# A change to a kernel

A Trainium2 kernel in raw Bass. Each change is traced through the code before it is run; then its result is given, and at the end why.

## The inputs

From the reference program:

~~~python
kernel_name = 'mk_decoder_preln_d1_seqx_r4_1d4873'
~~~

The reference program's inputs, by name, type and shape:

~~~text
x: float32 [8, 256, 256]
ctx_1024: float32 [8, 256, 256]
L0_attn_W_K: float32 [256, 256]
L0_attn_W_V: float32 [256, 256]
L0_attn_W1: float32 [64, 256]
L0_attn_W2: float32 [256, 64]
L0_attn_m1: float32 [64, 256]
L0_attn_m2: float32 [256, 64]
L0_xattn_Wq: float32 [256, 256]
L0_xattn_bq: float32 [256]
L0_xattn_Wk: float32 [256, 256]
L0_xattn_bk: float32 [256]
L0_xattn_Wv: float32 [256, 256]
L0_xattn_bv: float32 [256]
L0_ffn_Wqkv: float32 [6, 256, 3072]
L0_ffn_q_scale: float32 [6, 64]
L0_ffn_k_scale: float32 [6, 64]
L0_ffn_Wo: float32 [6, 1024, 256]
L0_ffn_ln_g: float32 [6, 256]
L0_ffn_ln_b: float32 [6, 256]
L0_ffn_W1: float32 [6, 256, 1364]
L0_ffn_b1: float32 [6, 1364]
L0_ffn_W2: float32 [6, 682, 256]
L0_ffn_b2: float32 [6, 256]
~~~

## The kernel

This version passes the check below. Parts that the changes do not touch are left out, as marked.

~~~python
import concourse.bass as bass
from concourse import mybir
from contextlib import ExitStack
FP32 = mybir.dt.float32
FP32R = mybir.dt.float32r
ALU = mybir.AluOpType
ACT = mybir.ActivationFunctionType
AXIS_X = mybir.AxisListType.X
P = 128
BATCH, TOKENS, DIM = 8, 256, 256
TILES = TOKENS // P
HALVES = DIM // P
MEMORY = 64
DEPTH, HEADS, HEAD_DIM, WINDOW = 6, 16, 64, 64
INNER = HEADS * HEAD_DIM
FFN = int(DIM * 4 * 2 / 3)
FFN_TILES = (FFN + P - 1) // P
FFN_REST = FFN - (FFN_TILES - 1) * P
# ... lines 19 to 23 left out
PAIRS = HEADS // 2
GROUPS = 2
GROUP_HEADS = HEADS // GROUPS
GROUP = GROUP_HEADS * HEAD_DIM
W1_COLS = 2 * FFN + FFN_TILES * P - FFN
BAND = TILES * P
# ... lines 30 to 32 left out
WIDE_FILLS = 7
WEIGHT_PIECES = (6, 6, 4, 3, 3, 3)
# ... lines 35 to 40 stand in the diff
    2: [("unit", 1, 3), ("rotate", 1, 2), ("turn", 1, 0)],
    3: [("rotate", 1, 3), ("project_out", 0), ("turn", 1, 1)],
# ... lines 43 to 49 left out
    11: [("value", 0), ("rotate", 0, 3), ("turn", 0, 1), ("unit", 0, 4), ("low", 0)],
    12: [("value", 1), ("down", 0), ("turn", 0, 2), ("low", 1)],
    13: [("value", 2), ("down", 1), ("turn", 0, 3), ("low", 2)],
# ... lines 53 to 64 stand in the diff
for _tick in range(HEADS):
    for _item in SCHEDULE[_tick]:
# ... lines 67 to 69 left out
def wait(eng, semaphore, value):
    if not isinstance(value, int) or value > 0:
        eng.wait_ge(semaphore, value)
def wait_apart(eng, semaphore, value, passed):
    eng.wait_ge(semaphore, value)
# ... lines 75 to 85 stand in the diff
        if isinstance(self.n, int) and HEADS * self.n + t - lag < 0:
            return None
        if not self.attend and t >= lag:
            return None
        return HEADS * self.n + t - lag
    def dense(self, t):
        for item in SCHEDULE[t]:
            kind = item[0]
            if kind in ("unit", "rotate", "turn"):
                if (self.late if item[1] else self.early):
                    yield item
            elif kind == "input":
                if self.early:
# ... lines 99 to 114 stand in the diff
                  switch="ffn", next_batch=1, ffn_batch=BATCH - 1))
    last = DEPTH - 1
    with eng.Fori(1, BATCH - 1) as b:
        slot(Slot(last * BATCH + b, last, next_batch=b + 1, ffn_batch=b - 1))
# ... lines 119 to 125 stand in the diff
        self.D = D
        self.qkv = two("w_qkv", [P, HALVES, 3, GROUPS, GROUP])
        self.out = two("w_out", [P, PAIRS, DIM])
        self.up = two("w_up", [P, HALVES, W1_COLS])
# ... lines 130 to 143 stand in the diff
        if blk < 2:
            return [[(s[:, k, c], self.qkv[0][:, k, c, blk, :], self.qkv[1][:, k, c, blk, :])] for k in range(HALVES) for c in range(3)]
        if blk == 2:
            return [[(s[:, k:k + 2], self.out[0][:, k:k + 2], self.out[1][:, k:k + 2])] for k in range(0, PAIRS, 2)]
        if blk < 5:
            pieces = []
            for a in range(0, FFN, 2 * P):
                b = min(a + 2 * P, FFN)
                at = FFN if blk == 3 else 0
                pieces.append([(s[:, :, a:b], self.up[0][:, :, at + a:at + b], self.up[1][:, :, at + a:at + b])])
            return pieces
# ... lines 155 to 188 stand in the diff
            return ctx.enter_context(nc.sbuf_tensor(name, shape, dt))
        def sem(name):
            return ctx.enter_context(nc.semaphore(name))
# ... lines 192 to 246 left out
        def _(sp):
            for k in range(QUAD):
                sp.dma_start(x[k][:], as_tiles(D["x"][k])).then_inc(x_in[0], 16)
            sp.dma_start(T["ident"][:], D["ident"]).then_inc(weights_in, 16)
            sp.dma_start(T["mask"][:], D["mask"]).then_inc(weights_in, 16)
            for dst, src in ((wk_mem, "mem_wk"), (w1t_mem, "mem_w1t"), (wq, "cross_wq"), (wk, "cross_wk"), (wv, "cross_wv")):
                sp.dma_start(dst[:], D[src].rearrange("(k p) n -> p k n", p=P)).then_inc(weights_in, 16)
            sp.dma_start(w2t_mem[:], D["mem_w2t"]).then_inc(weights_in, 16)
            sp.dma_start(bqk[:], D["cross_bqk"]).then_inc(weights_in, 16)
            sp.dma_start(bv[:], D["cross_bv"].broadcast_to([P, DIM])).then_inc(weights_in, 16)
            def load_context(k):
                sp.dma_start(ctxT[k % QUAD][:], D["ctxT"][k].rearrange("(k p) t -> p k t", p=P)).then_inc(ctx_in, 16)
            for k in range(QUAD):
                load_context(k)
# ... lines 261 to 273 stand in the diff
                    sp.dma_start(as_tiles(D["x2"][k]), x[k][:]).then_inc(x2_stored, 16)
                for j in range(QUAD):
                    k = i * QUAD + j
                    sp.wait_ge(normed, ln_index(i, 2, j) + 1)
                    sp.dma_start(as_tiles(D["y"][k]), y[j][:]).then_inc(y_stored, 16)
            sp.wait_ge(x2_stored, BATCH * 16)
            sp.wait_ge(y_stored, BATCH * 16)
# ... lines 281 to 355 left out
        def _(act):
            for i in range(QUADS):
                for j in range(QUAD):
# ... lines 359 to 365 stand in the diff
                for j in range(QUAD):
                    act.wait_ge(kv_ready, i * (2 * QUAD) + j + 1)
# ... lines 368 to 370 left out
                    last.then_inc(k_out, 1)
                for j in range(QUAD):
# ... lines 373 to 379 stand in the diff
                        act.wait_ge(y_stored, i * (16 * QUAD))
                    for m in range(HALVES):
                        last = act.activation(qT[j][:, m, :], bank[j][0][:, m, :], ACT.Identity, bias=bqk[:, m:m + 1])
                    last.then_inc(q_out, 1)
                for j in range(QUAD):
                    act.wait_ge(shift, i * QUAD + j + 1)
                    for t in range(TILES):
                        last = act.activation(pr[j][:, t, :], bank[j][1][:, t, :], ACT.Exp, bias=nb[j][:, t:t + 1],
# ... lines 388 to 394 stand in the diff
        @block.gpsimd
        def _(pool):
# ... lines 397 to 400 left out
            for i, s in LN_ORDER:
                for j in range(QUAD):
                    k = ln_index(i, s, j)
                    wait_apart(pool, moments, k + 1, passed)
                    pool.tensor_scalar(mv[j][:, :, 1], mv[j][:, :, 1], EPS, None, ALU.add).then_inc(pool_step, 1)
                    pool.wait_ge(pool_step, k + 2)
# ... lines 407 to 413 stand in the diff
            dve.tensor_copy(hidden_w[:], bank[0][1][:, :, 0:MEMORY]).then_inc(folded, 1)
# ... lines 415 to 434 left out
            for i in range(QUADS):
# ... lines 436 to 445 left out
                for j in range(QUAD):
# ... lines 447 to 450 left out
                    dve.tensor_scalar(nb[j][:], mx[j][:], -(DIM ** -0.5), None, ALU.mult).then_inc(shift, 1)
# ... lines 452 to 465 left out
def layers(nc, T, D, W):
    with ExitStack() as ctx:
        def sb(name, shape, dt=FP32):
            return ctx.enter_context(nc.sbuf_tensor(name, shape, dt))
        def sem(name):
            return ctx.enter_context(nc.semaphore(name))
        w_qkv, w_out, w_up, w_down = W.qkv, W.out, W.up, W.down
# ... lines 473 to 501 left out
        project = [ctx.enter_context(nc.psum_tensor(f"project{i}", [P, GROUP], FP32)) for i in range(2)]
        score = [ctx.enter_context(nc.psum_tensor(f"score{i}", [P, GROUP], FP32)) for i in range(2)]
        turned = ctx.enter_context(nc.psum_tensor("turned", [P, GROUP], FP32))
# ... lines 505 to 511 stand in the diff
        filled, act_read, dve_read = sem("filled"), sem("act_read"), sem("dve_read")
# ... lines 513 to 518 left out
        attn_projected, acc_read, shifted = sem("attn_projected"), sem("acc_read"), sem("shifted")
        ln_stated, ln_moments, ln_root, ln_done = sem("ln_stated"), sem("ln_moments"), sem("ln_root"), sem("ln_done")
        ln_floor = sem("ln_floor")
        wide_filled, wide_read = sem("wide_filled"), sem("wide_read")
        xn_high, xn_low = sem("xn_high"), sem("xn_low")
        h_high, h_low, h_used, res_ready = sem("h_high"), sem("h_low"), sem("h_used"), sem("res_ready")
# ... lines 525 to 532 left out
        def turn_fill(m, g, u):
# ... lines 534 to 544 stand in the diff
                wait(sp, parts_ready, layer * (BATCH * ROTATIONS))
                sp.dma_start(tables[:], D["rope"]).then_inc(tables_loaded, 16)
            def load_scales(layer):
                wait(sp, tables_built, layer)
                sp.dma_start(qk_scales[:], D["qk_scales"][layer].rearrange("(a b c) -> a b c", a=2, b=2).unsqueeze(0)
                             .broadcast_to([P, 2, 2, HEAD_DIM // 2])).then_inc(scales_loaded, 16)
            def load_mid(m, g):
                sp.wait_ge(act_read, unit_fill(m, g, 5))
                cols = slice(g * GROUP, (g + 1) * GROUP)
                sp.dma_start(v_mid[0:WINDOW, cols], v[WINDOW:P, 0, cols]).then_inc(mid_loaded, 16)
                sp.dma_start(v_mid[WINDOW:P, cols], v[0:WINDOW, 1, cols]).then_inc(mid_loaded, 16)
            def load_params(layer):
# ... lines 557 to 562 stand in the diff
                if s.early:
                    wait(sp, filled, n * FILLS + 2)
                    sp.dma_start(y_in[:], as_tiles(D["y"][s.next_batch])).then_inc(y_loaded, 16)
                if isinstance(n, int) and n == -1:
                    load_tables(0)
                    load_scales(0)
                    load_params(0)
# ... lines 570 to 575 stand in the diff
                    wait(sp, acc_read, f * 2 + 1 + 1)
                    if s.last:
                        sp.wait_ge(res_ready, f)
                    else:
                        wait(sp, xn_low, f + 1)
                    sp.dma_start(xn[1:SHIFT_WIDE + 1, :, P:DIM], res[0:SHIFT_WIDE, :, P:DIM]).then_inc(shifted, 16)
                    sp.dma_start(xn[SHIFT_WIDE + 1:P, :, P:DIM], res[SHIFT_WIDE:P - 1, :, P:DIM]).then_inc(shifted, 16)
                    sp.dma_start(xn[0:1, 1, P:DIM], res[P - 1:P, 0, P:DIM]).then_inc(shifted, 16)
# ... lines 584 to 610 stand in the diff
            PASSES = ((0, 0), (1, 0), (0, 1))
            def bank_free(x, m):
# ... lines 613 to 618 left out
                wait(pe, act_read, step * FILLS + y)
                if y <= DVE_READS:
                    wait(pe, dve_read, step * DVE_READS + y)
            def dense(s, item):
                n, kind = s.n, item[0]
# ... lines 624 to 632 left out
                elif kind == "unit":
                    g, u = item[1:]
# ... lines 635 to 641 stand in the diff
                    x = 2 + 10 * g + UNIT_AT[g][u]
# ... lines 643 to 648 left out
                elif kind == "turn":
# ... lines 650 to 655 left out
                    for p in range(4):
                        cols = slice(p * P, (p + 1) * P)
                        if u % 2:
                            last = pe.transpose(bank[:, cols], with_cos[:, u, cols], ident[:])
                        else:
                            pe.matmul(bank[:, cols], with_cos[:, u, cols], ident[:], start=True, stop=False, is_transpose=True)
                            last = pe.matmul(bank[:, cols], with_sin[:, u, cols], ident[:], start=False, stop=True, is_transpose=True)
                    last.then_inc(filled, 1)
# ... lines 664 to 670 stand in the diff
                        for a, w in PASSES:
                            last = pe.matmul(acc[:, t, :], oT[a][:, p, t * P:(t + 1) * P], w_out[w][:, p, :],
                                             start=(p == 0 and (a, w) == PASSES[0]), stop=(p == PAIRS - 1 and (a, w) == PASSES[-1]))
                    if t == TILES - 1:
                        last.then_inc(attn_projected, 1)
                elif kind == "norm_turn":
                    pe.wait_ge(ln_done, f + 1)
                    wait(pe, wide_read, f * WIDE_FILLS + 1)
# ... lines 679 to 681 left out
                    last.then_inc(wide_filled, 1)
                elif kind in ("gate", "value"):
# ... lines 684 to 691 stand in the diff
                        for h in range(HALVES):
                            for a, w in PASSES:
                                last = pe.matmul(wide[:, k, :], w_up[w][:, h, col:col + P], xnT[a][:, h, :],
                                                 start=(h == 0 and (a, w) == PASSES[0]), stop=(h == HALVES - 1 and (a, w) == PASSES[-1]))
                    last.then_inc(wide_filled, 1)
# ... lines 697 to 703 stand in the diff
                        j = 2 * i + k
                        rows = P if j < FFN_TILES - 1 else FFN_REST
# ... lines 706 to 710 left out
                    last.then_inc(h_used, 1)
            def pair_scores(s, t, H):
# ... lines 713 to 715 left out
                wait(pe, scores_masked, H)
                sides = [slice(HEAD_DIM * side, HEAD_DIM * side + HEAD_DIM) for side in range(2)]
                pe.sem_inc(passed, 1)
# ... lines 719 to 725 left out
            def turn_pair(t, H):
                pe.wait_ge(probs_scaled, H + 1)
                wait(pe, probsT_copied, H - 1)
# ... lines 729 to 733 left out
            def pair_mix(n, t, H, Q):
# ... lines 735 to 738 left out
                wait(pe, out_split, Q)
# ... lines 740 to 743 left out
                for o, cols, pT in sides:
                    pe.matmul(o[:, P:P + WINDOW], v_mid[:, cols], pT[:, P:P + WINDOW], start=True, stop=True)
                for o, cols, pT in sides:
# ... lines 747 to 752 stand in the diff
                        pair_scores(s, t, s.head(t, 0))
                    if t % 2 == 0 and s.head(t, 4) is not None:
                        pair_mix(s.n, (t - 4) % HEADS, s.head(t, 4), s.n * PAIRS + (t - 4) // 2)
                    if t % 2 == 1 and s.head(t, 2) is not None:
                        turn_pair((t - 2) % HEADS, s.head(t, 2))
                    for item in s.dense(t):
                        dense(s, item)
            pe.sem_inc(h_used, 1)
            run_slots(pe, slot)
        @block.scalar
        def _(act):
            def dense(s, item):
                n, kind = s.n, item[0]
                f = n - 1
                if kind == "input":
                    m = n + 1
                    for h in range(HALVES):
                        act.wait_ge(filled, m * FILLS + h + 1)
                        act.copy(xT[0][:, h, h:h + TOKENS], project[h][:, 0:TOKENS]).then_inc(act_read, 1)
                elif kind == "unit":
# ... lines 773 to 776 left out
                    if u < 4:
# ... lines 778 to 782 left out
                        act.copy(with_cos[:, u, :], bank[:]).then_inc(act_read, 1)
                    else:
                        wait(act, mixed, m * HEADS - HEADS + GROUP_HEADS * (g + 1) if not (isinstance(m, int) and m == 0) else 0)
                        act.copy(v[:, u - 4, g * GROUP:(g + 1) * GROUP], bank[:]).then_inc(act_read, 1)
                elif kind == "turn":
# ... lines 788 to 792 left out
                    dst = (kT if u % 2 else qT)[:, 4 * g:4 * g + 4, (u // 2) * P:(u // 2 + 1) * P]
                    act.copy(dst, bank[:].rearrange("p (a b) -> p a b", a=4)).then_inc(act_read, 1)
                elif kind == "norm_turn":
                    act.wait_ge(wide_filled, f * WIDE_FILLS + 1)
                    act.wait_ge(params_loaded, s.layer * 32 + 32)
                    at = 2 * FFN_TILES
# ... lines 799 to 804 left out
                elif kind == "gate":
                    i = item[1]
                    act.wait_ge(wide_filled, f * WIDE_FILLS + 2 + i)
                    if i == 0:
                        wait(act, h_low, f * 3 + 1)
# ... lines 810 to 814 left out
                elif kind == "value":
                    i = item[1]
                    act.wait_ge(wide_read, f * WIDE_FILLS + 5 + i + 1)
                    wait(act, h_used, f * 3 + i + 1)
                    if i < 2:
                        act.copy(hT[0][:], gates[:, 2 * i:2 * i + 2, :]).then_inc(h_high, 1)
                    else:
                        act.copy(hT[0][:, 0, :], gates[:, 4, :])
                        act.copy(hT[0][0:FFN_REST, 1, :], gates[0:FFN_REST, 5, :]).then_inc(h_high, 1)
            def slot(s):
                if isinstance(s.n, int) and s.n == -1:
                    act.wait_ge(cleared, 2)
                for t in range(HEADS):
                    H = s.head(t, 2)
                    if H is not None and t % 2 == 1:
                        act.wait_ge(probs_turned, H + 1)
                        wait(act, mixed, H - 1)
                        act.copy(probsT[:].rearrange("p a b -> p (a b)"), turned[:]).then_inc(probsT_copied, 2)
                    H = s.head(t, 4)
                    if H is not None and t % 2 == 0:
                        pair = ((t - 4) % HEADS) // 2
                        act.wait_ge(mixed, H + 2)
                        if pair == 0:
                            wait(act, attn_projected, s.n)
                        act.copy(oT[0][:, pair, :], mix[:, pair % 2, :]).then_inc(out_high, 1)
                    H = s.head(t, 0)
                    if H is not None:
                        act.wait_ge(scores_masked, H + 1)
                        for i in range(TILES):
                            cols = slice(i * P, (i + 1) * P)
                            last = act.activation(probs[:, t % 4, cols], probs[:, t % 4, cols], ACT.Exp,
                                                  bias=shift[:, t % 2, i:i + 1], scale=-1.0, accum_out=sums[:, t % 4, i:i + 1])
# ... lines 847 to 855 stand in the diff
            pool.memset(xn[0:1, 0, P:DIM], 0.0).then_inc(row_cleared, 1)
            for part in range(2):
                pool.memset(xT[part][:].bitcast(FP32), 0.0).then_inc(cleared, 1)
            def dense(s, item):
                n, kind = s.n, item[0]
                f = n - 1
                if kind == "rotate":
# ... lines 863 to 865 left out
                    if u % 2 == 0:
                        wait(pool, scores_masked, m * HEADS - HEADS + GROUP_HEADS * (g + 1) if not (isinstance(m, int) and m == 0) else 0)
# ... lines 868 to 884 left out
                elif kind == "norm_turn":
                    wait_apart(pool, xn_low, f + 1 + 1, passed)
                    if not s.last:
                        pool.memset(xn[0:1, 0, P:DIM], 0.0).then_inc(row_cleared, 1)
                    pool.wait_ge(params_loaded, s.layer * 32 + 32)
                    add = pool.tensor_tensor(res[:], res[:], b_down[:].unsqueeze(1).broadcast_to([P, TILES, DIM]), ALU.add)
                    if s.last:
                        add.then_inc(bias_added, 1)
                        pool.wait_ge(bias_added, s.ffn_batch + 1)
                        pool.wait_ge(x2_loaded, s.ffn_batch * 16 + 16)
                        add = pool.tensor_tensor(res[:], res[:], xn[:], ALU.add)
                        add.then_inc(x2_added, 1)
                        pool.wait_ge(x2_added, s.ffn_batch + 1)
                        pool.sem_inc(res_ready, 1)
                        pool.memset(xn[0:1, 0, P:DIM], 0.0).then_inc(row_cleared, 1)
                    else:
                        add.then_inc(res_ready, 1)
            def slot(s):
# ... lines 903 to 908 stand in the diff
            def build_tables(layer):
                dve.wait_ge(scales_loaded, layer * 16 + 16)
                dve.wait_ge(tables_loaded, layer * 16 + 16)
                for part in range(2):
                    scale = qk_scales[:, part].unsqueeze(1).broadcast_to([P, TILES, 2, HEAD_DIM // 2])
                    for k, sc in ((0, scale), (1, scale[:, :, ::-1, :])):
                        last = dve.tensor_tensor(tables[:, 2 * part + k].rearrange("p t (a b) -> p t a b", a=2),
                                                 tables[:, 2 * part + k].rearrange("p t (a b) -> p t a b", a=2), sc, ALU.mult)
                last.then_inc(tables_built, 1)
                dve.wait_ge(tables_built, layer + 1)
            def dense(s, item):
                n, kind = s.n, item[0]
                f = n - 1
                if kind == "input":
                    m = n + 1
                    for h in range(HALVES):
                        dve.wait_ge(act_read, m * FILLS + h + 1)
                        dve.tensor_tensor(xT[1][:, h, h:h + TOKENS], project[h][:, 0:TOKENS], xT[0][:, h, h:h + TOKENS].bitcast(FP32),
                                          ALU.subtract).then_inc(dve_read, 1)
                elif kind == "rotate":
# ... lines 929 to 935 left out
                    def table(k):
# ... lines 937 to 945 left out
                    dve.tensor_tensor(heads(with_cos[:, u, :]), heads(with_cos[:, u, :]), table(2 * c), ALU.mult).then_inc(parts_ready, 1)
# ... lines 947 to 984 left out
                elif kind == "low":
# ... lines 986 to 989 left out
                    else:
                        dve.tensor_tensor(hT[1][:, 0, :], gates[:, 4, :], hT[0][:, 0, :].bitcast(FP32), ALU.subtract)
                        dve.tensor_tensor(hT[1][0:FFN_REST, 1, :], gates[0:FFN_REST, 5, :], hT[0][0:FFN_REST, 1, :].bitcast(FP32),
                                          ALU.subtract).then_inc(h_low, 1)
                elif kind == "residual":
                    dve.wait_ge(h_used, f * 3 + 3 + 1)
                    dve.wait_ge(res_ready, f + 1)
                    dve.tensor_tensor(res[:], acc[:], res[:], ALU.add).then_inc(acc_read, 1)
            def slot(s):
                if isinstance(s.n, int) and s.n == -1:
                    build_tables(0)
                for t in range(HEADS):
                    h4 = (t - 1) % 4
                    before = s.head(t, 1)
                    if before is not None:
                        dve.wait_ge(exp_done, before + 1)
                        dve.reciprocal(inv_sums[:, h4, :], sums[:, h4, :]).then_inc(sums_inverted, 1)
                    H = s.head(t, 0)
                    if H is not None:
                        if t % GROUP_HEADS == 0:
                            dve.wait_ge(rotated, s.n * ROTATIONS + 4 * (t // GROUP_HEADS) + 4)
                        dve.wait_ge(scores_ready, H + 1)
                        wait(dve, probs_turned, H - 3)
                        dve.sem_inc(passed, 1)
                        for i, (a, b) in enumerate(((0, P), (P, BAND))):
                            last = dve.tensor_tensor_reduce(out=probs[:, t % 4, a:b], in0=score[t % 2][:, a:b], in1=mask[:, a:b],
                                                            scale=query_scale[:, i, t:t + 1], scalar=3e38, op0=ALU.add, op1=ALU.min,
                                                            accum_out=shift[:, t % 2, i:i + 1])
                        last.then_inc(scores_masked, 1)
                    if before is not None:
                        dve.wait_ge(sums_inverted, before + 1)
                        for i, (a, b) in enumerate(((0, P), (P, BAND))):
                            last = dve.tensor_scalar(probs[:, h4, a:b], probs[:, h4, a:b], inv_sums[:, h4, i:i + 1], None, ALU.mult)
                        last.then_inc(probs_scaled, 1)
                    if t % 2 == 0 and s.head(t, 4) is not None:
                        pair = ((t - 4) % HEADS) // 2
                        dve.wait_ge(out_high, s.n * PAIRS + (t - 4) // 2 + 1)
                        dve.tensor_tensor(oT[1][:, pair, :], mix[:, pair % 2, :], oT[0][:, pair, :].bitcast(FP32),
# ... lines 1028 to 1037 stand in the diff
def decoder_kernel(nc, D):
    with ExitStack() as ctx:
        T = {
            "ident": ctx.enter_context(nc.sbuf_tensor("ident", [P, P], FP32)),
            "mask": ctx.enter_context(nc.sbuf_tensor("mask", [P, BAND], FP32)),
            "half": ctx.enter_context(nc.sbuf_tensor("half", [P, GROUP_HEADS], FP32)),
        }
        W = Weights(nc, ctx, D)
# ... lines 1046 to 1068 left out
def kernel(**inputs):
# ... lines 1070 to 1072 left out
    a = {k: np.asarray(v) for k, v in inputs.items()}
    def columns(rows):
        tiles = (rows.shape[1] + P - 1) // P
# ... lines 1076 to 1081 stand in the diff
        "ctxT": a["ctx_1024"].transpose(0, 2, 1),
        "mem_wk": a["L0_attn_W_K"],
        "mem_w1t": a["L0_attn_W1"].T,
        "mem_w2t": a["L0_attn_W2"].T,
        "cross_wq": a["L0_xattn_Wq"],
        "cross_wk": a["L0_xattn_Wk"],
# ... lines 1088 to 1097 stand in the diff
        "qk_scales": np.concatenate([a["L0_ffn_q_scale"], a["L0_ffn_k_scale"]], axis=1),
    }
    arrays.update(shape_constants())
    arrays = {k: np.ascontiguousarray(v) for k, v in arrays.items()}
    nc = bacc.Bacc("TRN2", target_bir_lowering=False, num_devices=1)
# ... lines 1103 to 1108 stand in the diff
    r = run_bass_kernel_spmd(nc, [{f"in_{name}": v for name, v in arrays.items()}], core_ids=[0])
    return r.results[0]["out"]
~~~

## The check

Each version is built for the chip and then run in the instruction-level simulator with its race detector on. The run must end, and the outputs must be finite and agree with the reference within bounds. A version can fail by a data race, a semaphore race, a deadlock, NaN or inf, wrong values, a read of memory that it has not written, or a refusal by the build. The simulator fills memory that was never written with NaN and refuses most reads of bytes that still belong to an earlier tile. The race detector takes semaphore waits and drains, with what follows from them, as order. Queue order serves between TensorE's matmuls and transposes, except in the row-tile case below; on another engine it does not order a compute instruction's write after an earlier compute instruction's read, whatever the distance. It also counts as data races, when nothing orders them, two engines on one PSUM bank and 32-partition quadrant, reads included; two matmuls from different row tiles of one tiling mode into one bank and quadrant; and two Pool instructions in which different Q7 cores both read or both write the same 16 partitions, the cores being counted from each operand's start partition. A wait on an engine's compute instruction covers its earlier compute instructions. Most reads of SBUF or PSUM bytes last written under another tensor's name are refused, padding included.

## Change 1, to the kernel above

~~~diff
--- before.py
+++ after.py
@@ -35,6 +35,12 @@
 LAYER_PIECES = sum(WEIGHT_PIECES)
 PIECES_UPTO = [sum(WEIGHT_PIECES[:blk]) for blk in range(len(WEIGHT_PIECES) + 1)]
 WEIGHT_LOADS = (32, 64, 80, 112, 112, 144)
+LAYER_COLS = (HALVES * 3 * GROUP, HALVES * 3 * GROUP, PAIRS * DIM, HALVES * FFN, HALVES * FFN, FFN_TILES * DIM)
+COLS_UPTO = [sum(LAYER_COLS[:blk]) for blk in range(len(LAYER_COLS) + 1)]
+SLOT_CHUNKS, CHUNK_PIECES = 2, 2
+LAYER_CHUNKS = SLOT_CHUNKS * (BATCH - 2)
+CHUNK = COLS_UPTO[-1] // LAYER_CHUNKS
+PIECE = CHUNK // CHUNK_PIECES
 SCHEDULE = {
     0: [("unit", 1, 0)],
     1: [("rotate", 1, 0), ("unit", 1, 1), ("rotate", 1, 1), ("unit", 1, 2)],
@@ -53,12 +59,8 @@
     14: [("down", 2)],
     15: [("unit", 0, 5), ("residual",)],
 }
-SPLITS = {
-    "projections": {0: [(0, 0), (0, 1)], 3: [(0, 2), (0, 3)], 4: [(0, 4), (0, 5)],
-                    8: [(1, 0)], 9: [(1, 1)], 11: [(1, 2)], 12: [(1, 3)], 13: [(1, 4)], 14: [(1, 5)]},
-    "ffn": {7: [(2, 0), (2, 1)], 8: [(2, 2), (2, 3)], 11: [(3, 0), (3, 1)], 12: [(3, 2)], 13: [(4, 0), (4, 1)],
-            14: [(4, 2), (5, 0)], 15: [(5, 1), (5, 2)]},
-}
+SPLIT_HIGH = {3: [(0, 0), (0, 1)], 12: [(1, 0)], 13: [(1, 1)]}
+SPLIT_LOW = {4: [(0, 0), (0, 1)], 14: [(1, 0)], 15: [(1, 1)]}
 TABLES_TICK = 6
 SHIFT_WIDE = 112
 UNIT_AT, TRANSPOSE_AT = [{}, {}], [{}, {}]
@@ -75,11 +77,12 @@
     eng.sem_inc(passed, 1)
 class Slot:
     def __init__(self, n, layer=0, attend=True, ffn=True, late=True, early=True,
-                 late_layer=None, early_layer=None, switch=None, next_batch=None, ffn_batch=None):
+                 late_layer=None, early_layer=None, switch=None, next_batch=None, ffn_batch=None, chunk=None):
         self.n, self.layer, self.attend, self.ffn, self.late, self.early = n, layer, attend, ffn, late, early
         self.late_layer = layer if late_layer is None else late_layer
         self.early_layer = layer if early_layer is None else early_layer
         self.switch = switch
+        self.chunk = chunk
         self.last = isinstance(layer, int) and layer == DEPTH - 1
         self.next_batch, self.ffn_batch = next_batch, ffn_batch
     def head(self, t, lag):
@@ -99,16 +102,14 @@
                     yield item
             elif self.ffn:
                 yield item
-    def splits(self, t):
-        return SPLITS.get(self.switch, {}).get(t, [])
-def run_slots(eng, slot, before_layer=None):
+    def splits(self, table, t):
+        return table.get(t, []) if self.chunk is not None else []
+def run_slots(eng, slot):
     slot(Slot(-1, attend=False, ffn=False, late=False, next_batch=0))
     slot(Slot(0, ffn=False, next_batch=1))
     with eng.Fori(0, DEPTH - 1) as layer:
-        if before_layer:
-            before_layer(layer)
         with eng.Fori(1, BATCH - 1) as b:
-            slot(Slot(layer * BATCH + b, layer, next_batch=b + 1, ffn_batch=b - 1))
+            slot(Slot(layer * BATCH + b, layer, next_batch=b + 1, ffn_batch=b - 1, chunk=(b - 1) * SLOT_CHUNKS))
         slot(Slot(layer * BATCH + (BATCH - 1), layer, early_layer=layer + 1, switch="projections",
                   next_batch=0, ffn_batch=BATCH - 2))
         slot(Slot(layer * BATCH + BATCH, layer, late_layer=layer + 1, early_layer=layer + 1,
@@ -119,7 +120,7 @@
     slot(Slot(STEPS - 1, last, early=False, ffn_batch=BATCH - 2))
     slot(Slot(STEPS, last, attend=False, late=False, early=False, ffn_batch=BATCH - 1))
 class Weights:
-    STAGING = HALVES * 3 * GROUP
+    STAGING = (SLOT_CHUNKS + 1) * CHUNK
     def __init__(self, nc, ctx, D):
         def two(name, shape):
             return [ctx.enter_context(nc.sbuf_tensor(f"{name}{part}", shape, FP32R)) for part in range(2)]
@@ -130,14 +131,18 @@
         self.down = two("w_down", [P, FFN_TILES, DIM])
         self.staging = ctx.enter_context(nc.sbuf_tensor("staging", [P, self.STAGING], FP32))
         self.loaded, self.high, self.low = (ctx.enter_context(nc.semaphore(name)) for name in ("w_loaded", "w_high", "w_low"))
+        self.raw_loaded, self.chunk_high, self.chunk_low = (ctx.enter_context(nc.semaphore(name))
+                                                            for name in ("raw_loaded", "chunk_high", "chunk_low"))
+        self.chunk_stored = ctx.enter_context(nc.semaphore("chunk_stored"))
+        self.fetched = [ctx.enter_context(nc.semaphore(f"w_fetched{blk}")) for blk in range(len(LAYER_COLS))]
     def staged(self, blk):
         if blk < 2:
-            return self.staging[:].rearrange("p (k c n) -> p k c n", k=HALVES, c=3)
+            return self.staging[:, 0:HALVES * 3 * GROUP].rearrange("p (k c n) -> p k c n", k=HALVES, c=3)
         if blk == 2:
             return self.staging[:, 0:PAIRS * DIM].rearrange("p (k n) -> p k n", k=PAIRS)
         if blk == 5:
             return self.staging[:, 0:FFN_TILES * DIM].rearrange("p (k n) -> p k n", k=FFN_TILES)
-        at = 0 if blk == 3 else self.STAGING - HALVES * FFN
+        at = 0 if blk == 3 else HALVES * 3 * GROUP - HALVES * FFN
         return self.staging[:, at:at + HALVES * FFN].rearrange("p (k n) -> p k n", k=HALVES)
     def split_views(self, blk):
         s = self.staged(blk)
@@ -155,34 +160,73 @@
         pieces = [[(s[:, k:k + 2], self.down[0][:, k:k + 2], self.down[1][:, k:k + 2])] for k in (0, 2)]
         return pieces + [[(s[0:rows, k], self.down[0][0:rows, k], self.down[1][0:rows, k])
                           for k, rows in ((FFN_TILES - 2, P), (FFN_TILES - 1, FFN_REST))]]
-    def stage(self, sp, blk, layer):
+    def stage(self, sp, blk):
         if blk != 4:
-            wait(sp, self.low, layer * LAYER_PIECES + PIECES_UPTO[4 if blk == 5 else blk])
+            wait(sp, self.low, PIECES_UPTO[4 if blk == 5 else blk])
         dst = self.staged(blk)
         if blk < 2:
-            src = self.D["w_qkv"][layer].rearrange("(k p) (c g n) -> k p c g n", p=P, c=3, g=GROUPS)
+            src = self.D["w_qkv"].rearrange("(k p) (c g n) -> k p c g n", p=P, c=3, g=GROUPS)
             for k in range(HALVES):
                 sp.dma_start(dst[:, k], src[k, :, :, blk, :]).then_inc(self.loaded, 16)
         elif blk == 2:
-            sp.dma_start(dst, self.D["w_out"][layer].rearrange("(k p) n -> p k n", p=P)).then_inc(self.loaded, 16)
+            sp.dma_start(dst, self.D["w_out"].rearrange("(k p) n -> p k n", p=P)).then_inc(self.loaded, 16)
         elif blk < 5:
             cols = slice(FFN, 2 * FFN) if blk == 3 else slice(0, FFN)
-            sp.dma_start(dst, self.D["w_up"][layer][:, cols].rearrange("(k p) n -> p k n", p=P)).then_inc(self.loaded, 16)
+            sp.dma_start(dst, self.D["w_up"][:, cols].rearrange("(k p) n -> p k n", p=P)).then_inc(self.loaded, 16)
         else:
             full = (FFN_TILES - 1) * P
             sp.dma_start(dst[:, 0:FFN_TILES - 1],
-                         self.D["w_down"][layer][0:full, :].rearrange("(k p) n -> p k n", p=P)).then_inc(self.loaded, 16)
-            sp.dma_start(dst[0:FFN_REST, FFN_TILES - 1], self.D["w_down"][layer][full:FFN, :]).then_inc(self.loaded, 16)
-    def split_high(self, act, blk, piece, layer):
-        act.wait_ge(self.loaded, layer * WEIGHT_LOADS[-1] + WEIGHT_LOADS[blk])
+                         self.D["w_down"][0:full, :].rearrange("(k p) n -> p k n", p=P)).then_inc(self.loaded, 16)
+            sp.dma_start(dst[0:FFN_REST, FFN_TILES - 1], self.D["w_down"][full:FFN, :]).then_inc(self.loaded, 16)
+    def split_high(self, act, blk, piece):
+        act.wait_ge(self.loaded, WEIGHT_LOADS[blk])
         for raw, high, _ in self.split_views(blk)[piece]:
             last = act.copy(high, raw)
         last.then_inc(self.high, 1)
-    def split_low(self, dve, blk, piece, layer):
-        dve.wait_ge(self.high, layer * LAYER_PIECES + PIECES_UPTO[blk] + piece + 1)
+    def split_low(self, eng, blk, piece):
+        eng.wait_ge(self.high, PIECES_UPTO[blk] + piece + 1)
         for raw, high, low in self.split_views(blk)[piece]:
-            last = dve.tensor_tensor(low, raw, high.bitcast(FP32), ALU.subtract)
+            last = eng.tensor_tensor(low, raw, high.bitcast(FP32), ALU.subtract)
         last.then_inc(self.low, 1)
+    def chunk_views(self, h, piece=None):
+        a, b = (0, CHUNK) if piece is None else (piece * PIECE, (piece + 1) * PIECE)
+        return self.staging[:, h * CHUNK + a:h * CHUNK + b], self.staging[:, SLOT_CHUNKS * CHUNK + a:SLOT_CHUNKS * CHUNK + b]
+    def chunk_at(self, layer, chunk, h):
+        return layer * LAYER_CHUNKS + chunk + h
+    def load_chunk(self, sp, layer, chunk, h):
+        wait(sp, self.chunk_stored, self.chunk_at(layer, chunk, 0) * 32 + 1)
+        sp.dma_start(self.chunk_views(h)[0], self.D["w_next"][layer][:, chunk + h, :]).then_inc(self.raw_loaded, 16)
+    def chunk_split_high(self, act, layer, chunk, h, piece):
+        if piece == 0:
+            act.wait_ge(self.raw_loaded, self.chunk_at(layer, chunk, 0) * 16 + SLOT_CHUNKS * 16)
+            act.wait_ge(self.chunk_stored, self.chunk_at(layer, chunk, h) * 32 + 1)
+        raw, high = self.chunk_views(h, piece)
+        act.copy(high.bitcast(FP32R), raw).then_inc(self.chunk_high, 1)
+    def chunk_split_low(self, pool, layer, chunk, h, piece):
+        pool.wait_ge(self.chunk_high, self.chunk_at(layer, chunk, h) * CHUNK_PIECES + piece + 1)
+        raw, high = self.chunk_views(h, piece)
+        pool.tensor_tensor(raw.bitcast(FP32R), raw, high, ALU.subtract).then_inc(self.chunk_low, 1)
+    def store_chunk(self, sp, layer, chunk, h):
+        raw, high = self.chunk_views(h)
+        sp.wait_ge(self.chunk_high, self.chunk_at(layer, chunk, h) * CHUNK_PIECES + CHUNK_PIECES)
+        sp.dma_start(self.D["w_parts"][layer, 0][:, chunk + h, :], high).then_inc(self.chunk_stored, 16)
+        sp.wait_ge(self.chunk_low, self.chunk_at(layer, chunk, h) * CHUNK_PIECES + CHUNK_PIECES)
+        sp.dma_start(self.D["w_parts"][layer, 1][:, chunk + h, :], raw).then_inc(self.chunk_stored, 16)
+    def fetch(self, sp, blk, layer):
+        sp.wait_ge(self.chunk_stored, layer * (LAYER_CHUNKS * 32) + LAYER_CHUNKS * 32 + 1)
+        for part in range(2):
+            cols = self.D["w_parts"][layer, part].rearrange("p c n -> p (c n)")[:, COLS_UPTO[blk]:COLS_UPTO[blk + 1]]
+            if blk < 2:
+                dst = self.qkv[part][:, :, :, blk, :]
+                cols = cols.rearrange("p (k c n) -> p k c n", k=HALVES, c=3)
+            elif blk == 2:
+                dst, cols = self.out[part][:], cols.rearrange("p (k n) -> p k n", k=PAIRS)
+            elif blk < 5:
+                dst = self.up[part][:, :, FFN:2 * FFN] if blk == 3 else self.up[part][:, :, 0:FFN]
+                cols = cols.rearrange("p (k n) -> p k n", k=HALVES)
+            else:
+                dst, cols = self.down[part][:], cols.rearrange("p (k n) -> p k n", k=FFN_TILES)
+            sp.dma_start(dst.bitcast(FP32), cols).then_inc(self.fetched[blk], 16)
 def front(nc, T, D, W):
     with ExitStack() as ctx:
         def sb(name, shape, dt=FP32):
@@ -261,13 +305,13 @@
             for k in range(QUAD, BATCH):
                 sp.dma_start(x[k][:], as_tiles(D["x"][k])).then_inc(x_in[1], 16)
             for blk in range(len(WEIGHT_PIECES) - 1):
-                W.stage(sp, blk, 0)
+                W.stage(sp, blk)
             for i in range(QUADS):
                 if i > 0:
                     sp.wait_ge(kv_ready, i * (2 * QUAD))
                     for j in range(QUAD):
                         load_context(i * QUAD + j)
-                    W.stage(sp, len(WEIGHT_PIECES) - 1, 0)
+                    W.stage(sp, len(WEIGHT_PIECES) - 1)
                 for j in range(QUAD):
                     k = i * QUAD + j
                     sp.wait_ge(cross_added, k + 1)
@@ -359,7 +403,7 @@
                     act.wait_ge(turned, (i * 2 + 0) * QUAD + j + 1)
                     act.copy(xnT[j][:], bank[j][0][:]).then_inc(turned_out, 1)
                 for piece in range(WEIGHT_PIECES[3 * i]):
-                    W.split_high(act, 3 * i, piece, 0)
+                    W.split_high(act, 3 * i, piece)
                 for j in range(QUAD):
                     act.wait_ge(hid_ready, i * QUAD + j + 1)
                     act.activation(hidT[j][:], bank[j][1][0:MEMORY, 0, :], ACT.Gelu).then_inc(hid_act, 1)
@@ -373,7 +417,7 @@
                     act.wait_ge(turned, (i * 2 + 1) * QUAD + j + 1)
                     act.copy(xnT[j][:], bank[j][0][:]).then_inc(turned_out, 1)
                 for piece in range(WEIGHT_PIECES[1 + 3 * i]):
-                    W.split_high(act, 1 + 3 * i, piece, 0)
+                    W.split_high(act, 1 + 3 * i, piece)
                 for j in range(QUAD):
                     act.wait_ge(q_ready, i * QUAD + j + 1)
                     if i > 0:
@@ -388,7 +432,7 @@
                                               scale=DIM ** -0.5, accum_out=sm[j][:, t:t + 1])
                     last.then_inc(probs, 1)
                 for piece in range(WEIGHT_PIECES[2 + 3 * i]):
-                    W.split_high(act, 2 + 3 * i, piece, 0)
+                    W.split_high(act, 2 + 3 * i, piece)
                 for j in range(QUAD):
                     act.wait_ge(probs_turned, i * QUAD + j + 1)
                     act.copy(prT[j][:], bank[j][0][:]).then_inc(probs_out, 1)
@@ -407,7 +451,7 @@
                     pool.tensor_tensor(rstd[j][:], mv[j][:, :, 1], T["half"][:, 0:TILES], ALU.pow).then_inc(root, 1)
                 for blk in {(0, 0): (0,), (0, 1): (1, 2), (0, 2): (3,), (1, 1): (4, 5)}.get((i, s), ()):
                     for piece in range(WEIGHT_PIECES[blk]):
-                        W.split_low(pool, blk, piece, 0)
+                        W.split_low(pool, blk, piece)
         @block.vector
         def _(dve):
             dve.wait_ge(folded_ready, 1)
@@ -505,7 +549,7 @@
         mix = ctx.enter_context(nc.psum_tensor("mix", [P, 2, TOKENS], FP32))
         wide = ctx.enter_context(nc.psum_tensor("wide", [P, 2, TOKENS], FP32))
         acc = ctx.enter_context(nc.psum_tensor("acc", [P, TILES, DIM], FP32))
-        w_low = W.low
+        w_fetched = W.fetched
         params_loaded, scales_loaded, tables_built = sem("params_loaded"), sem("scales_loaded"), sem("tables_built")
         cleared, mid_loaded = sem("cleared"), sem("mid_loaded")
         y_loaded, res_loaded, y_stored = sem("y_loaded"), sem("res_loaded"), sem("y_stored")
@@ -534,11 +578,11 @@
             return m * FILLS + (2 + 10 * g + TRANSPOSE_AT[g][u])
         def rotation(m, g, u):
             return m * ROTATIONS + (4 * g + u + 1)
-        def last_use(blk, piece, layer):
+        def last_use(blk, layer):
             m = layer * BATCH
             return [(filled, m * FILLS - FILLS + (2 + UNIT_AT[0][5])), (filled, m * FILLS - FILLS + (12 + UNIT_AT[1][5])),
-                    (attn_projected, m), (wide_filled, m * WIDE_FILLS - WIDE_FILLS + 2 + piece),
-                    (wide_filled, m * WIDE_FILLS - WIDE_FILLS + 5 + piece), (h_used, m * 3 - 3 + piece + 1 + 1)][blk]
+                    (attn_projected, m), (wide_filled, m * WIDE_FILLS - WIDE_FILLS + 4),
+                    (wide_filled, m * WIDE_FILLS), (h_used, m * 3 + 1)][blk]
         @block.sync
         def _(sp):
             def load_tables(layer):
@@ -557,6 +601,9 @@
                 wait(sp, acc_read, layer * (2 * BATCH) + 1)
                 sp.dma_start(params[:], D["params"][layer]).then_inc(params_loaded, 16)
                 sp.dma_start(b_down[:], D["b_down"][layer].unsqueeze(0).broadcast_to([P, DIM])).then_inc(params_loaded, 16)
+            def fetch(blk, layer):
+                sp.wait_ge(*last_use(blk, layer + 1))
+                W.fetch(sp, blk, layer)
             def slot(s):
                 n = s.n
                 f = n - 1
@@ -570,6 +617,12 @@
                 if s.ffn:
                     wait(sp, y_stored, f * 16 + 1)
                     sp.dma_start(res[:], as_tiles(D["y"][s.ffn_batch])).then_inc(res_loaded, 16)
+                if s.chunk is not None:
+                    for h in range(SLOT_CHUNKS):
+                        W.load_chunk(sp, s.layer, s.chunk, h)
+                if s.switch == "projections":
+                    fetch(0, s.layer)
+                    load_scales(s.layer + 1)
                 if s.switch == "projections":
                     load_tables(s.layer + 1)
                 if s.ffn:
@@ -584,27 +637,32 @@
                 if s.late:
                     load_mid(n, 1)
                 if s.switch == "projections":
-                    W.stage(sp, 1, s.layer + 1)
-                    W.stage(sp, 2, s.layer + 1)
+                    fetch(1, s.layer)
                 if s.switch == "ffn":
-                    W.stage(sp, 3, s.layer + 1)
-                    W.stage(sp, 4, s.layer + 1)
-                    W.stage(sp, 5, s.layer + 1)
+                    fetch(2, s.layer)
+                if s.chunk is not None:
+                    W.store_chunk(sp, s.layer, s.chunk, 0)
+                if s.switch == "ffn":
+                    fetch(3, s.layer)
+                    fetch(4, s.layer)
                 if s.ffn and s.last:
                     sp.wait_ge(xn_low, f + 1 + 1)
                     sp.dma_start(xn[:], as_tiles(D["x2"][s.ffn_batch])).then_inc(x2_loaded, 16)
                 if s.early:
                     load_mid(n + 1, 0)
+                if s.chunk is not None:
+                    W.store_chunk(sp, s.layer, s.chunk, 1)
                 if s.ffn:
                     wait(sp, acc_read, f * 2 + 2 + 1)
                     sp.dma_start(as_tiles(D["out" if s.last else "y"][s.ffn_batch]), res[:]).then_inc(y_stored, 16)
                 if s.switch == "ffn":
+                    fetch(5, s.layer)
                     load_params(s.layer + 1)
-            def before_layer(layer):
-                W.stage(sp, 0, layer + 1)
-                load_scales(layer + 1)
             sp.sem_inc(y_stored, 1)
-            run_slots(sp, slot, before_layer)
+            sp.sem_inc(W.chunk_stored, 1)
+            for blk in range(len(LAYER_COLS)):
+                sp.sem_inc(W.fetched[blk], 1)
+            run_slots(sp, slot)
             sp.wait_ge(y_stored, STEPS * 16 + 1)
         @block.tensor
         def _(pe):
@@ -635,7 +693,7 @@
                     m = n if g else n + 1
                     c, t = (u % 2, u // 2) if u < 4 else (2, u - 4)
                     if u == 0:
-                        pe.wait_ge(w_low, (s.late_layer if g else s.early_layer) * LAYER_PIECES + PIECES_UPTO[g + 1])
+                        pe.wait_ge(w_fetched[g], (s.late_layer if g else s.early_layer) * 32 + 1)
                         if g == 0:
                             pe.wait_ge(act_read, m * FILLS + 2)
                             pe.wait_ge(dve_read, m * DVE_READS + 2)
@@ -664,7 +722,7 @@
                 elif kind == "project_out":
                     t = item[1]
                     if t == 0:
-                        pe.wait_ge(w_low, s.layer * LAYER_PIECES + PIECES_UPTO[3])
+                        pe.wait_ge(w_fetched[2], s.layer * 32 + 1)
                         pe.wait_ge(out_split, f * PAIRS + PAIRS)
                         wait(pe, acc_read, f * 2 + 1)
                     for p in range(PAIRS):
@@ -684,8 +742,10 @@
                     i = item[1]
                     x = 2 + i if kind == "gate" else 5 + i
                     if x == 2:
-                        pe.wait_ge(w_low, s.layer * LAYER_PIECES + PIECES_UPTO[5])
+                        pe.wait_ge(w_fetched[3], s.layer * 32 + 1)
                         pe.wait_ge(xn_low, f + 1 + 1)
+                    elif x == 5:
+                        pe.wait_ge(w_fetched[4], s.layer * 32 + 1)
                     pe.wait_ge(wide_read, f * WIDE_FILLS + x - 1 + 1)
                     for k in range(2):
                         col = (2 * i + k) * P + (FFN if kind == "gate" else 0)
@@ -697,7 +757,7 @@
                 elif kind == "down":
                     i = item[1]
                     if i == 0:
-                        pe.wait_ge(w_low, s.layer * LAYER_PIECES + PIECES_UPTO[6])
+                        pe.wait_ge(w_fetched[5], s.layer * 32 + 1)
                         pe.wait_ge(acc_read, f * 2 + 1 + 1)
                     pe.wait_ge(h_low, f * 3 + i + 1 + 1)
                     for k in range(2):
@@ -747,6 +807,7 @@
                     pe.matmul(o[:, P + WINDOW:TOKENS], v[:, 1, cols], pT[:, P + WINDOW:TOKENS], start=True, stop=True).then_inc(mixed, 1)
             def slot(s):
                 if isinstance(s.n, int) and s.n == -1:
+                    pe.wait_ge(W.low, LAYER_PIECES)
                     pe.wait_ge(cleared, 2)
                 for t in range(HEADS):
                     if t % 2 == 0 and s.head(t, 0) is not None:
@@ -847,9 +908,8 @@
                         last.then_inc(exp_done, 1)
                     for item in s.dense(t):
                         dense(s, item)
-                    for blk, piece in s.splits(t):
-                        act.wait_ge(*last_use(blk, piece, s.layer + 1))
-                        W.split_high(act, blk, piece, s.layer + 1)
+                    for h, piece in s.splits(SPLIT_HIGH, t):
+                        W.chunk_split_high(act, s.layer, s.chunk, h, piece)
             run_slots(act, slot)
         @block.gpsimd
         def _(pool):
@@ -903,6 +963,8 @@
                 for t in range(HEADS):
                     for item in s.dense(t):
                         dense(s, item)
+                    for h, piece in s.splits(SPLIT_LOW, t):
+                        W.chunk_split_low(pool, s.layer, s.chunk, h, piece)
             run_slots(pool, slot)
         @block.vector
         def _(dve):
@@ -1028,10 +1090,6 @@
                                           ALU.subtract).then_inc(out_split, 1)
                     for item in s.dense(t):
                         dense(s, item)
-                    for blk, piece in s.splits(t):
-                        W.split_low(dve, blk, piece, s.layer + 1)
-                    if s.switch == "projections" and t == TABLES_TICK:
-                        build_tables(s.layer + 1)
             for semaphore in (acc_read, xn_low, wide_read, h_low):
                 dve.sem_inc(semaphore, 1)
             run_slots(dve, slot)
@@ -1076,6 +1134,15 @@
         padded = np.zeros((rows.shape[0], tiles * P), rows.dtype)
         padded[:, :rows.shape[1]] = rows
         return padded.reshape(rows.shape[0], tiles, P).transpose(0, 2, 1)
+    def next_weights(qkv, out, up, down):
+        layers = len(qkv)
+        qkv = qkv.reshape(layers, HALVES, P, 3, GROUPS, GROUP).transpose(0, 2, 4, 1, 3, 5).reshape(layers, P, COLS_UPTO[2])
+        out = out.reshape(layers, PAIRS, P, DIM).transpose(0, 2, 1, 3).reshape(layers, P, LAYER_COLS[2])
+        up = up.reshape(layers, HALVES, P, 2, FFN).transpose(0, 2, 3, 1, 4)[:, :, ::-1].reshape(layers, P, 2 * HALVES * FFN)
+        padded = np.zeros((layers, FFN_TILES * P, DIM), down.dtype)
+        padded[:, :FFN] = down
+        down = padded.reshape(layers, FFN_TILES, P, DIM).transpose(0, 2, 1, 3).reshape(layers, P, LAYER_COLS[5])
+        return np.concatenate([qkv, out, up, down], axis=2).reshape(layers, P, LAYER_CHUNKS, CHUNK)
     b1 = a["L0_ffn_b1"]
     arrays = {
         "x": a["x"],
@@ -1088,10 +1155,11 @@
         "cross_wv": a["L0_xattn_Wv"],
         "cross_bqk": np.concatenate([columns(a["L0_xattn_bq"][None])[0], columns(a["L0_xattn_bk"][None])[0]], axis=1),
         "cross_bv": a["L0_xattn_bv"][None],
-        "w_qkv": a["L0_ffn_Wqkv"],
-        "w_out": a["L0_ffn_Wo"],
-        "w_up": a["L0_ffn_W1"],
-        "w_down": a["L0_ffn_W2"],
+        "w_qkv": a["L0_ffn_Wqkv"][0],
+        "w_out": a["L0_ffn_Wo"][0],
+        "w_up": a["L0_ffn_W1"][0],
+        "w_down": a["L0_ffn_W2"][0],
+        "w_next": next_weights(a["L0_ffn_Wqkv"][1:], a["L0_ffn_Wo"][1:], a["L0_ffn_W1"][1:], a["L0_ffn_W2"][1:]),
         "b_down": a["L0_ffn_b2"],
         "params": np.concatenate([columns(b1[:, :FFN]), columns(b1[:, FFN:]), columns(a["L0_ffn_ln_g"]),
                                   columns(a["L0_ffn_ln_b"])], axis=2),
@@ -1103,6 +1171,7 @@
     D = {name: nc.dram_tensor(f"in_{name}", v.shape, mybir.dt.from_np(v.dtype), kind="ExternalInput").ap()
          for name, v in arrays.items()}
     D["out"] = nc.dram_tensor("out", (BATCH, TOKENS, DIM), FP32, kind="ExternalOutput").ap()
+    D["w_parts"] = nc.dram_tensor("w_parts_scratch", (DEPTH - 1, 2, P, LAYER_CHUNKS, CHUNK), FP32, kind="Internal").ap()
     for name in ("x2", "y"):
         D[name] = nc.dram_tensor(f"{name}_scratch", (BATCH, TOKENS, DIM), FP32, kind="Internal").ap()
     decoder_kernel(nc, D)
~~~

### Trace

1. Hunks in order.
- Constants: `LAYER_COLS`, `CHUNK`, `PIECE`; `SPLITS` becomes `SPLIT_HIGH`/`SPLIT_LOW`.
- `Slot` gains `chunk`; `run_slots` loses `before_layer` and passes `chunk=(b - 1) * SLOT_CHUNKS`.
- `Weights`: larger `staging`; semaphores `raw_loaded`, `chunk_high`, `chunk_low`, `chunk_stored`, `fetched[0..5]`; `stage` serves layer 0 only; chunk load, split, store and `fetch` are new.
- Front: the calls lose the layer argument.
- Layers: `w_fetched`; `last_use` is per block; SP loads chunks, stores them, fetches blocks and calls `load_scales` in the projections slot.
- PE waits on `w_fetched`; ACT splits high, Pool splits low.
- DVE loses both its split loop and the `build_tables(s.layer + 1)` call.
- Host: `next_weights`, `w_next`, DRAM scratch `w_parts`.

2. Sizes. FFN = 682, FFN_TILES = 6, FFN_REST = 42, GROUP = 512. `LAYER_COLS` = 3072, 3072, 2048, 1364, 1364, 1536; the sum is 12456. `LAYER_CHUNKS` = 2·6 = 12, CHUNK = 1038, PIECE = 519, with no remainder. `STAGING` = 3114 against 3072 before, 168 bytes more per partition. The full SBUF total cannot be formed from the printed lines. b runs 1..6, so chunk + h covers 0..11.

3. Does the host order match `fetch`? qkv is transposed to (layer, p, g, k, c, n), so block g holds (k c n). `up` is reversed over its two halves, so block 3 is columns FFN..2·FFN, matching `dst = self.up[part][:, :, FFN:2 * FFN] if blk == 3`. `down` is padded to 768 rows. All agree.

4. Chunk handshake, first trip (layer 0, b = 1). `chunk_stored` starts at 1 by `sp.sem_inc(W.chunk_stored, 1)`; `load_chunk` waits for 0·32+1 = 1. ACT waits `raw_loaded` ≥ 32, the sum of both loads, so neither can stand in for the other. The high buffer is shared: for h = 1 ACT waits `chunk_stored` ≥ 33, both stores of h = 0. A middle trip, b = 4: chunk = 6, loads wait for 193, which is six chunks stored. Last, b = 6: the h = 1 stores end at 385, and `fetch` waits 384 + 1. Closed by those counts.

5. Can Pool overwrite raw before ACT has read it? `pool.wait_ge(self.chunk_high, ... + piece + 1)` follows ACT's copy of that piece. SP stores raw only after `chunk_low` reaches two more. The in-place Pool subtraction uses SBUF only, which Pool may touch.

6. Does ACT at tick 12 block SP? `store_chunk(…, 0)` comes before `load_mid(n + 1, 0)`, whose fill is read at tick 15. Its pieces are made at ticks 3 and 4. The second store needs ticks 12 to 15. No cycle appears in the printed lines.

7. Fetch against last use, layer 0. Slot 7: block 0 waits for fill (m = 7, group 0, unit 5), made in slot 6. Block 1 waits for the same of group 1, in slot 7. Slot 8: block 2 waits `attn_projected` ≥ 8; blocks 3 and 4 wait `wide_filled` ≥ 53 and 56; block 5 waits `h_used` ≥ 25, with the initial one counted. PE waits 33 on each for layer 1. `fetched` starts at 1 and each fetch adds 32. Those agree.

8. The removed DVE lines. Old: `if s.switch == "projections" and t == TABLES_TICK: build_tables(s.layer + 1)`. `build_tables` holds `dve.wait_ge(tables_loaded, layer * 16 + 16)`, `dve.wait_ge(scales_loaded, …)`, the multiplication of the rope tables by the scales, the increment of `tables_built`, and a wait on it. The only remaining printed call is `build_tables(0)` in slot −1. Is it moved anywhere? Pool's and ACT's hunks add only chunk splits; left-out lines are unchanged and so hold no relocated call.

9. SP still reloads. In slot 7 of layer 0, `load_scales(1)` waits `tables_built` ≥ 1, met by the first build. `load_tables(1)` waits `parts_ready` ≥ 64, i.e. all rotations of m = 0..7, whose group 1 ends at tick 3 of slot 7. Then a DMA writes all of `tables`, signalling only `tables_loaded`.

10. Who reads next? In slot 7 the early items run with m = 8, for instance `("rotate", 0, 3)` at tick 11, and DVE executes `dve.tensor_tensor(..., table(2 * c), ALU.mult)`. Does anything order that read after the DMA's writes? The `tables_loaded` wait was inside `build_tables` and is no longer reached after slot −1. A DMA's data is known to have landed once its full semaphore count has been waited for, as the Trainium skill's DMA page states. Lines 929 to 935 are left out; the old code needed no wait there, since DVE itself had waited in the build.

11. Thus no wait on `tables_loaded` orders the DMA write of `tables` in slot 7 before DVE's m = 8 rotations, whichever happens first in time. That is met in the first layer.

12. Later consequence. In layer 1's projections slot (n = 15) `load_scales(2)` waits `tables_built` ≥ 2. The only increment was the first, so SP stops there for ever and fetches 1 to 5 never come. Layer 1 would also rotate by unscaled tables, giving wrong values if the run got that far.

13. Front to layers: the staging bytes are overwritten first in slot 1, after SP waited on fills that PE made behind `pe.wait_ge(W.low, LAYER_PIECES)`. This holds for the layer-0 splits.

14. Weighing. The chunk pipeline closes. The lost `build_tables` call leaves two certain faults on the printed lines: an unordered table reload and read at slot 7, and a hang at slot 15. The race comes earlier in the run and stands on every schedule. A hidden wait on `tables_built` in the left-out rotate lines would turn it into a hang instead. The forecast is a data race on `tables`, with deadlock the second candidate.

Verdict before the run: it fails with a data race (chance of passing: 4 in 100).

### Result

The version failed with a data race.

~~~text
RaceCondition: Single-core race (core 0)
READ(w_up0) without proper synchronization with prior op WRITE(w_up0) that updates w_fetched3 to 17, but this READ only waited on w_fetched3 >= 1. The prior op is SDMA packets on HWDGE queue of SP (qSPDynamicHW) engines 0,1,2,3,4,5,6,7,8,9,10,11,12,13,14,15 (#184 on engine 0).
Prior Instruction I-1554 :  SP DMACopy out=[dt.float32@w_up0_set+682:[[2900, 128], [1450, 2], [1, 682]], R64[SP_bcreg0_lo:SP_bcreg0_hi]] in=[dt.float32@w_parts_scratch_set:R[SP_tmp_1552][[12456, 128], [682, 2], [1, 682]], R64[SP_bcreg0_lo:SP_bcreg0_hi]] queue=qSPDynamicHW mode=Copy oob_is_err=True cce_op=AluOpType.bypass single_packet=False ant_dge_precooked=True  update:S[w_fetched3]+=16
Current Instruction I-4134 :  PE Matmult out=[dt.float32@wide_set+256:[[512, 128], [1, 256]]] in=[dt.float32r@nT0_set:[[512, 128], [1, 256]], dt.float32r@w_up0_set+640:[[2900, 128], [1, 128]]] start_tensor_calc=True stop_tensor_calc=False tile_size=(128, 128) tile_position=(0, 0) 
~~~

## Trying a fix

Steps 8 to 12 found a different fault; this message concerns `w_up0`. PE reads 128 columns from 640: `value` with i = 2, k = 1 has col = 5 * 128, so its padded tile covers 640..767. The SP write covers 682..1363, the gate block 3, with `w_fetched3` reaching 17. They share 682..767. The new `last_use` line lets fetch 3 start at `wide_filled` 8 * 7 - 7 + 4 = 53, the last gate; that value tile is fill 56. Block 3 must wait for `m * WIDE_FILLS`, as block 4 does; narrowing the matmul would also change its output. Gate tiles start at 682 and never touch block 4. The `build_tables` call that steps 8 to 12 miss is restored too, since `load_scales` in slot 15 needs `tables_built` at 2.

~~~diff
--- before.py
+++ after.py
@@ -582,5 +582,5 @@
             m = layer * BATCH
             return [(filled, m * FILLS - FILLS + (2 + UNIT_AT[0][5])), (filled, m * FILLS - FILLS + (12 + UNIT_AT[1][5])),
-                    (attn_projected, m), (wide_filled, m * WIDE_FILLS - WIDE_FILLS + 4),
+                    (attn_projected, m), (wide_filled, m * WIDE_FILLS),
                     (wide_filled, m * WIDE_FILLS), (h_used, m * 3 + 1)][blk]
         @block.sync
@@ -1091,4 +1091,6 @@
                     for item in s.dense(t):
                         dense(s, item)
+                    if s.switch == "projections" and t == TABLES_TICK:
+                        build_tables(s.layer + 1)
             for semaphore in (acc_read, xn_low, wide_read, h_low):
                 dve.sem_inc(semaphore, 1)
~~~

Fetch 3 now follows every read of its columns. SP already waited for 56 in fetch 4 directly afterwards, so no new cycle arises. At tick 6 DVE has made the 64 `parts_ready` counts that `load_tables(1)` awaits, and fetch 0 ahead of it needs only slot 6. Each build then raises `tables_built` for the next layer. No space is added. The remaining risk is a fault in the later layers, which the failed run never reached. Chance of passing: 77 in 100.

The patched version passed the check.

The run confirms the two edits together; neither was tested alone, and the patched version was not run on a chip. The wait for fill 56 cures the `w_up0` fault and gives up only the overlap of fetch 3 with the value fills, while fetch 4 waited for 56 already. Neither edit takes the chunk pipeline back. The pass does not show whether the `tables` pair would have been reported.

## Why change 1 failed

The rule comes from the check: a DMA write must be ordered, by semaphore waits or drains and what follows from them, after every earlier engine read of its bytes, padding columns included. Before the change ACT and DVE wrote these columns piece by piece, at tick 11 of the ffn slot, ahead of the value fill at tick 13; the order likely ran through the `wide_read` counts, whose DVE lines are left out.

The second loss has its own rule: a wait for a count needs increments that add up to it. `load_scales` asks for one more `tables_built` in each layer, and only `build_tables` supplies it, besides scaling the reloaded tables.

The overlap feeds only `wide` rows 42 to 127 of that tile, and the printed copies keep `gates[0:FFN_REST, 5, :]`, so on a chip this pair likely leaves the output unchanged (not run).

The trace in hindsight. The forecast of a data race was right. The cause was wrong: the trace blamed `tables`, the message names `w_up0`. Step 7 held the deciding counts, 53 and 56, but its "Those agree" is false for block 3. Step 14's "The chunk pipeline closes" overlooks the `w_up0` pair, and its "certain" and "stands on every schedule" are too strong for the `tables` pair.

Steps 8 to 12 describe a genuine loss: the patched version restores the `build_tables(s.layer + 1)` call. The race of steps 10 and 11 rested partly on left-out rotate lines, and the hang of step 12 was not reached. The message confirms neither.

To carry over. When per-piece writes to a weight buffer become one DMA gated on a last use, compute the full column range of every matmul, padded last tile included, and wait for the last reader of any overlapping column.
